# Attention scores computed per tile in node layout and transposed once per group, with the semaphores of PSUM bank 6 and the hT ring reworked

A Trainium2 kernel in raw Bass, reviewed for correctness before it was run.

## The reference

~~~python
import numpy as np
import jax
import jax.numpy as jnp
def _softmax(x, axis=-1):
    return jax.nn.softmax(x, axis=axis)
def _gelu(x):
    return jax.nn.gelu(x, approximate=True)
def _silu(x):
    return jax.nn.silu(x)
def _sigmoid(x):
    return jax.nn.sigmoid(x)
def _layernorm(x, axis=-1, eps=1e-05):
    m = jnp.mean(x, axis=axis, keepdims=True)
    v = jnp.var(x, axis=axis, keepdims=True)
    return (x - m) / jnp.sqrt(v + eps)
def _scatter_add(tgt, idx, src, axis=0):
    return tgt.at[idx].add(src)
def _segment_sum(src, seg, n):
    return jax.ops.segment_sum(src, seg, n)
kernel_name = 'mk_adj_preln_d2_adj_r2_f9cbfe'
def setup_inputs(seed: int=0):
    np.random.seed(seed)
    _w = jnp.asarray
    def _rec_inputs():
        import jax
        import jax.numpy as jnp
        _gk = jax.random.key(seed)
        x = -0.0002928 + 1 * jax.random.normal(jax.random.fold_in(_gk, 1), (2048, 512), jnp.float32)
        _w = (1.0 + jnp.arange(2048, dtype=jnp.float32)) ** (-0.5)
        _w = _w / _w.mean()
        _pij = jnp.clip(0.00195312 * _w[:, None] * _w[None, :], 0.0, 1.0)
        _a = jax.random.uniform(jax.random.fold_in(_gk, 2), (2048, 2048)) < _pij
        _af = _a.astype(jnp.float32)
        adj = _af
        return (x, adj)
    x, adj = _rec_inputs()
    def _L0_gnn_setup():
        import jax, jax.numpy as jnp
        import numpy as np
        N = 2048
        D_IN = 512
        H = 16
        DH = D_IN // H
        ALPHA = 0.2
        MASK_VAL = -65500.0
        key = jax.random.key(seed)
        ks = jax.random.split(key, 7)
        x = jax.random.normal(ks[0], (N, D_IN), dtype=jnp.float32)
        adj = jax.random.randint(ks[1], (N, N), 0, 2).astype(jnp.float32)
        s = 1.0 / np.sqrt(D_IN)
        W_seq = jax.random.normal(ks[2], (D_IN, D_IN), dtype=jnp.float32) * s
        a1 = jax.random.normal(ks[3], (DH,), dtype=jnp.float32) / np.sqrt(DH)
        a2 = jax.random.normal(ks[4], (DH,), dtype=jnp.float32) / np.sqrt(DH)
        W_out = jax.random.normal(ks[5], (D_IN, D_IN), dtype=jnp.float32) * s
        b_out = jax.random.normal(ks[6], (D_IN,), dtype=jnp.float32) * 0.01
        return {'x': x, 'adj': adj, 'W_seq': W_seq, 'a1': a1, 'a2': a2, 'W_out': W_out, 'b_out': b_out}
    _L0_gnn_all = _L0_gnn_setup()
    _L0_gnn_in = {k: v for k, v in _L0_gnn_all.items() if k in ('W_seq', 'a1', 'a2', 'W_out', 'b_out')}
    del _L0_gnn_all
    def _L1_gnn_setup():
        import jax, jax.numpy as jnp
        import numpy as np
        N = 4096
        D = 512
        def adjacent_mat(adj):
            adj = adj + jnp.eye(adj.shape[0], dtype=adj.dtype)
            deg = jnp.sum(adj, axis=1)
            dinv = jnp.where(deg > 0, deg ** (-0.5), 0.0).astype(adj.dtype)
            return dinv[:, None] * adj * dinv[None, :]
        key = jax.random.key(seed)
        k1, k2 = jax.random.split(key)
        x = jax.random.normal(k1, (N, D), dtype=jnp.float32)
        Coefficient2 = 1e-08 * jnp.ones((N, N), dtype=jnp.float32)
        A = jax.random.uniform(k2, (N, N), dtype=jnp.float32)
        return {'x': x, 'Coefficient2': Coefficient2, 'A': A}
    _L1_gnn_all = _L1_gnn_setup()
    _L1_gnn_in = {k: v for k, v in _L1_gnn_all.items() if k in ()}
    del _L1_gnn_all
    return {'x': x, 'adj': adj, 'L0_gnn_W_seq': _L0_gnn_in['W_seq'], 'L0_gnn_a1': _L0_gnn_in['a1'], 'L0_gnn_a2': _L0_gnn_in['a2'], 'L0_gnn_W_out': _L0_gnn_in['W_out'], 'L0_gnn_b_out': _L0_gnn_in['b_out']}
def reference(x, adj, L0_gnn_W_seq, L0_gnn_a1, L0_gnn_a2, L0_gnn_W_out, L0_gnn_b_out):
    import jax
    import jax.numpy as jnp
    def _L0_gnn_ref(x, adj, W_seq, a1, a2, W_out, b_out):
        import jax, jax.numpy as jnp
        import numpy as np
        N = 2048
        D_IN = 512
        H = 16
        DH = D_IN // H
        ALPHA = 0.2
        MASK_VAL = -65500.0
        seq = (x @ W_seq).reshape(N, H, DH)
        score1 = jnp.einsum('nhd,d->hn', seq, a1)
        score2 = jnp.einsum('nhd,d->hn', seq, a2)
        scores = score1[:, :, None] + score2[:, None, :]
        scores = jax.nn.leaky_relu(scores, negative_slope=ALPHA)
        scores = scores + (1.0 - adj)[None, :, :] * MASK_VAL
        attn = jax.nn.softmax(scores, axis=-1)
        hidden = jnp.einsum('hij,jhd->ihd', attn, seq).reshape(N, D_IN)
        hidden = hidden @ W_out + b_out
        return jax.nn.elu(hidden)
    def _L1_gnn_ref(x, Coefficient2, A):
        import jax, jax.numpy as jnp
        import numpy as np
        N = 4096
        D = 512
        def adjacent_mat(adj):
            adj = adj + jnp.eye(adj.shape[0], dtype=adj.dtype)
            deg = jnp.sum(adj, axis=1)
            dinv = jnp.where(deg > 0, deg ** (-0.5), 0.0).astype(adj.dtype)
            return dinv[:, None] * adj * dinv[None, :]
        A_c = jax.lax.stop_gradient(A)
        adj = adjacent_mat((A_c + A_c.T) * 0.5)
        y = Coefficient2 @ adj
        y = y @ x
        return y
    h = jnp.maximum(_layernorm(x, axis=-1), 0.0)
    x = x + _L0_gnn_ref(h, adj, L0_gnn_W_seq, L0_gnn_a1, L0_gnn_a2, L0_gnn_W_out, L0_gnn_b_out)
    h = jnp.maximum(_layernorm(x, axis=-1), 0.0)
    x = x + _L1_gnn_ref(h, adj, adj)
    return x
_drawn_inputs = setup_inputs
def setup_inputs(seed=0):
    import zlib
    import numpy as np
    out = dict(_drawn_inputs(seed))
    spreads = {}
    factors = {'L0_gnn_a1': 4.87, 'L0_gnn_b_out': 5.03}
    for name, (base, spread) in spreads.items():
        noise = np.random.default_rng([zlib.crc32(name.encode()), seed]).standard_normal(out[name].shape)
        drawn = base * np.exp(spread * noise) if base else spread * noise
        out[name] = jnp.asarray(drawn.astype(out[name].dtype))
    for name, factor in factors.items():
        out[name] = (out[name] * factor).astype(out[name].dtype)
    return out
~~~

## The kernel before

This version passed the check below.

Parts that the change does not touch are left out, as marked.

~~~python
from contextlib import ExitStack
import concourse.bass as bass
from concourse import mybir
P = 128
F32 = mybir.dt.float32
BF16 = mybir.dt.bfloat16
F16 = mybir.dt.float16
FP8 = mybir.dt.float8e4
U32 = mybir.dt.uint32
U8 = mybir.dt.uint8
ALU = mybir.AluOpType
ACT = mybir.ActivationFunctionType
AX_X = mybir.AxisListType.X
ds = bass.ds
class Semaphores:
    def __init__(self, sem):
        self.settled = sem("settled")
        self.w_in = sem("w_in")
        self.a_in = sem("a_in")
        self.x_first = sem("x_first")
        self.x_rest = sem("x_rest")
        self.adj_in0 = sem("adj_in0")
# ... lines 23 to 51 left out
        self.s12_ps = sem("s12_ps")
        self.s12_sb = sem("s12_sb")
        self.rows_sb = sem("rows_sb")
        self.rows_out = sem("rows_out")
# ... lines 56 to 118 left out
def gat_gcn(nc, x, adj, w_seq, a1, a2, w_out, b_out, out):
    N, D = x.shape
    DH = a1.shape[0]
    H = D // DH
    NT = N // P
    KC = D // P
    G = 4
    NG = NT // G
    HALF = N // 2
    TU = NT // 2
    CJ = 4
    NCH = NT // CJ
    NPART = 3
    W33 = DH + 1
    SLOT = H * W33
    ALPHA = 0.2
    EPS = 1e-5
    BIG = 2.0 ** 90
    TINY = 2.0 ** -50
    G_SCALE = 2.0 ** 10
    Z_SCALE = 2.0 ** 5
    LO_SCALE = 2.0 ** 11
    ONE8 = 0x38
    DVE_JT = ((3, 11), (3, 11))
    DVE_PER_HEAD = len(DVE_JT[0]) + len(DVE_JT[1])
    s1_dram = nc.dram_tensor("s1_rows", [H, N], F32, kind="Internal").ap()
    with ExitStack() as ctx:
        def sb(name, shape, dt):
            return ctx.enter_context(nc.sbuf_tensor(name, shape, dt))
        def sem(name):
            return ctx.enter_context(nc.semaphore(name))
        adj_t = sb("adj_t", [P, NT, N], FP8)
        adj_n = sb("adj_n", [P, NT, N], FP8)
        nodes = sb("nodes", [P, NT, SLOT], F32)
        wmat = sb("wmat", [P, KC, D], F32)
        masks = sb("masks", [P, 32768], FP8)
        small_bufs = sb("small_bufs", [P, 3 * N], BF16)
        rows = sb("rows", [P, 2, HALF], F32)
        work = sb("work", [P, 8192], F32)
        ident = sb("ident", [P, P], F32)
        ident_b = sb("ident_b", [P, P], BF16)
        ones_b = sb("ones_b", [P, P], BF16)
        zeros_b = sb("zeros_b", [P, NT], BF16)
        ones_p = sb("ones_p", [P, P], F32)
        ones_f = sb("ones_f", [2 * H, P], F32)
        a12 = sb("a12", [P, 2, DH], F32)
        w12 = sb("w12", [P, KC, 2 * H], F32)
        stats = sb("stats", [P, G, 6], F32)
        mv = sb("mv", [P, G, 2], F32)
        std = sb("std", [P, G], F32)
        rstd = sb("rstd", [P, NT], F32)
        nmr = sb("nmr", [P, NT], F32)
        rowsum = sb("rowsum", [P, NT], F32)
        empty = sb("empty", [P, NT], F32)
        colsum = sb("colsum", [P, NT], F32)
        dinv = sb("dinv", [P, NT], F32)
        dsum = sb("dsum", [P, NT], F32)
        st_grp = sb("st_grp", [2 * H, G * P], F32)
        s12 = sb("s12", [P, NT, 2 * H], F32)
        gmax = sb("gmax", [2 * H, NG], F32)
        smax = sb("smax", [2 * H, 1], F32)
        dmax = sb("dmax", [2 * H, 2 * H], F32)
        cmax = sb("cmax", [P, H], F32)
        tdiff = sb("tdiff", [P, NT, H], F32)
        tsum = sb("tsum", [P, NT, H], F32)
        tmin = sb("tmin", [P, NT, H], F32)
        v2 = sb("v2", [P, NT, 2, H], F32)
        u2 = sb("u2", [P, NT, 2, H], F32)
        n_empty = sb("n_empty", [P, 1], F32)
        kall = sb("kall", [P, NT, H], F32)
        nall = sb("nall", [P, NT, H], F32)
        s2cmp = sb("s2cmp", [P, NT, H], F32)
        kbias = sb("kbias", [P, 2, NT], F32)
        negs2 = sb("negs2", [P, 2, NT], F32)
        rden = sb("rden", [P, 2, TU], F32)
        x_slot = nodes[:, :, 0:D]
        seq = nodes[:, :, :].rearrange("p t (h c) -> p t h c", c=W33)
        stage = masks[:, :].bitcast(F32)
        adj_in = stage[:, 0:2 * N].rearrange("p (b n) -> p b n", b=2)
        adj_b = stage[:, 2 * N:3 * N].bitcast(BF16).rearrange("p (b n) -> p b n", b=2)
        h_buf = stage[:, 3 * N:3 * N + 2 * D].rearrange("p (b n) -> p b n", b=2)
        adj_t8 = adj_t[:, :, :].bitcast(U8)
        adj_n8 = adj_n[:, :, :].bitcast(U8)
        mM = masks[:, 0:16384].rearrange("p (c j i) -> p c j i", c=NCH, j=CJ)
        mN = masks[:, 16384:32768].rearrange("p (c j i) -> p c j i", c=NCH, j=CJ)
        g_parts = masks[:, :].bitcast(F16).rearrange("p (t s n) -> p t s n", s=2, n=D)
        wa_tmp = small_bufs[:, 0:2 * KC * D].bitcast(F32).rearrange("p (k h d) -> p k h d", k=KC, d=DH)
        s_buf = small_bufs[:, 0:2 * N].rearrange("p (b t i) -> p b t i", b=2, t=NT)
        a_buf = small_bufs[:, 0:N].bitcast(FP8).rearrange("p (b t i) -> p b t i", b=2, t=NT)
        z_tmp = small_bufs[:, 2 * N:2 * N + 4 * D].bitcast(F32).rearrange("p (b n) -> p b n", b=2)
        o_tmp = small_bufs[:, N:N + 4 * D].bitcast(F32).rearrange("p (b n) -> p b n", b=2)
        st_rows = rows[0:2 * H, :, :].rearrange("p b n -> p (b n)")
        hT = work[:, 0:KC * G * P].rearrange("p (k n) -> p k n", k=KC)
        VALS = NPART * NT * 2 * W33
        parts = work[:, 0:2 * VALS].rearrange("p (b q t s c) -> p b q t s c", b=2, q=NPART, t=NT, s=2)
# ... lines 214 to 226 left out
        ps = ctx.enter_context(nc.psum_tensor("ps", [P, 8, 512], F32))
        ps_adj = [ps[:, 4 + b, :].bitcast(BF16).rearrange("p (t i) -> p t i", i=P) for b in range(2)]
        acc = [ps[:, 4 * b:4 * b + 4, :].rearrange("p b (t c) -> p (b t) c", t=2) for b in range(2)]
        s = Semaphores(sem)
        def x_loads(t, b):
            return 8 * (t - b) + 16
        def settle(eng):
            eng.sem_inc(s.settled, 1)
        def start_rings(eng, *names):
            for name in names:
                eng.sem_inc(name, 2)
        block = ctx.enter_context(nc.Block())
        @block.sync
        def _(sp):
# ... lines 241 to 248 left out
            sp.dma_start(adj_in[:, 1, :], adj_tiles[1]).then_inc(s.adj_in1, 16)
            for g in range(2, NG):
                sp.dma_start(x_slot[:, g * G:(g + 1) * G, :], x_t[g]).then_inc(s.x_rest, 16)
            with sp.Fori(0, NT // 2 - 1) as i:
# ... lines 253 to 255 left out
                sp.dma_start(adj_in[:, 1, :], adj_tiles[ds(2 * i + 3, 1)].rearrange("a p n -> (a p) n")).then_inc(s.adj_in1, 16)
            sp.wait_ge(s.rows_sb, NG)
            sp.wait_ge(s.small, 1)
            sp.dma_start(s1_dram, st_rows[0:H, :]).then_inc(s.rows_out, 16)
# ... lines 260 to 275 left out
            with sp.Fori(0, NT // 2 - 1) as i:
# ... lines 277 to 279 left out
                sp.dma_start(xr[:, 1, :], x_tiles[ds(2 * i + 3, 1)].rearrange("a p n -> (a p) n")).then_inc(s.xr_in1, 16)
            sp.sem_inc(s.out_done0, 16)
            sp.sem_inc(s.out_done1, 16)
            out_tiles = out.rearrange("(t p) n -> t p n", p=P)
            with sp.Fori(0, NT // 2) as i:
# ... lines 285 to 291 left out
        def _(pool):
            nc.gpsimd.memset(ident[:, :], 0.0).then_inc(s.consts0, 1)
            nc.gpsimd.memset(ones_b[:, :], 1.0).then_inc(s.consts, 1)
            nc.gpsimd.memset(ones_f[:, :], 1.0).then_inc(s.consts, 1)
            nc.gpsimd.memset(ones_p[:, :], 1.0).then_inc(s.consts, 1)
            nc.gpsimd.memset(zeros_b[:, :], 0.0).then_inc(s.consts, 1)
            pool.wait_ge(s.consts0, 1)
            nc.gpsimd.affine_select(out=ident[:, :], in_=ident[:, :], compare_op=ALU.not_equal, fill=1.0, base=0,
                                    pattern=[[-1, P]], channel_multiplier=1).then_inc(s.consts, 1)
            pool.wait_ge(s.consts, 5)
            nc.gpsimd.tensor_copy(ident_b[:, :], ident[:, :]).then_inc(s.consts, 1)
            pool.wait_ge(s.w_in, 16)
            pool.wait_ge(s.a_in, 32)
# ... lines 305 to 353 left out
        def _(act):
# ... lines 355 to 360 left out
            def cast_adj(t, b):
                act.wait_ge(s.adj_in0 if b == 0 else s.adj_in1, x_loads(t, b))
                settle(act)
                nc.scalar.activation(adj_n8[:, ds(t, 1), :].rearrange("p a n -> p (a n)"), adj_in[:, b, :], ACT.Copy,
                                     scale=float(ONE8), accum_out=rowsum[:, ds(t, 1)]).then_inc(s.adj_cast, 1)
            def tiles(g, last):
                for k in range(G):
                    t = G * g + k
# ... lines 369 to 371 left out
                    if not (last and k >= G - 2):
# ... lines 373 to 375 left out
                        relu_tile(t + 2, b)
                    if k == 1 and not last:
                        sqrt_var(g + 1)
                    act.wait_ge(s.seq_ps, t + 1)
                    settle(act)
                    nc.scalar.activation(seq[:, ds(t, 1), :, 0:DH].rearrange("p a h c -> p (a h) c"),
                                         ps[:, 2 + b, :].rearrange("p (h c) -> p h c", c=DH), ACT.Copy)\
                        .then_inc(s.seq_sb, 1)
                    act.wait_ge(s.at_ps1, t + 3)
                    settle(act)
                    nc.scalar.activation(adj_t8[:, NT // 2:NT, ds(P * t, P)], ps_adj[1], ACT.Copy, scale=float(ONE8))\
                        .then_inc(s.at_sb1, 1)
# ... lines 388 to 392 left out
            cast_adj(0, 0)
            with act.Fori(0, NG - 1) as g:
                tiles(g, False)
            tiles(NG - 1, True)
            act.wait_ge(s.small, 4)
            nc.scalar.activation(v2[:, :, 0, :], tdiff[:, :, :], ACT.Exp).then_inc(s.v_ready, 1)
# ... lines 399 to 402 left out
            def unit(h, b, ih):
                act.wait_ge(s.row_in0 if ih == 0 else s.row_in1, 16 * h + 16)
                act.wait_ge(s.bias_ready, h + 1)
                for c in range(NCH):
                    act.wait_ge(s.mask_used, 2 * NCH * h + NCH * ih + c + 1)
                    settle(act)
                    todo = [k for k in range(CJ) if c * CJ + k not in DVE_JT[ih]]
                    for k in todo:
                        step = nc.scalar.activation(mM[:, c, k, :], rows[:, ih, :], ACT.Sigmoid,
# ... lines 412 to 420 left out
            for n in range(4):
                act.wait_ge(s.ne_ps, n + 1)
                nc.scalar.activation(ne_row[:, n * 512:(n + 1) * 512], ps[:, 4 + n, :], ACT.Copy, saturate=False).then_inc(s.ne_sb, 1)
            def pack_hidden(t, k):
                b = k % 2
                act.wait_ge(s.hid_ps, t + 1)
                settle(act)
                nc.scalar.activation(hid[:, b, :].rearrange("p (h c) -> p h c", c=DH),
                                     seq[:, ds(t, 1), :, 0:DH].rearrange("p a h c -> p (a h) c"), ACT.Copy)\
                    .then_inc(s.hid_cp, 1)
            def hidden_T(t, k):
                b = k % 2
                act.wait_ge(s.hid_ps, t + 3)
                act.wait_ge(s.o_ps, t + 1)
                nc.scalar.activation(hT2[:, b, :], ps[:, b, :], ACT.Copy).then_inc(s.hid_T, 1)
            def scaled_relu(t, b):
                act.wait_ge(s.glo, t + 1)
                settle(act)
                nc.scalar.activation(xb[:, b, :], x_slot[:, ds(t, 1), :].rearrange("p a n -> p (a n)"), ACT.Relu,
                                     bias=nmr[:, ds(t, 1)], scale=rstd[:, ds(t, 1)]).then_inc(s.xg_ready, 1)
            def sqrt2(g):
                act.wait_ge(s.ln2_var, g + 1)
                nc.scalar.activation(std[:, :], mv[:, :, 1], ACT.Sqrt).then_inc(s.ln2_std, 1)
            def out_group(g, first=False, last=False):
                for k in range(G):
                    b = k % 2
                    t = G * g + k
                    if not (last and k >= G - 2):
                        pack_hidden(t + 2, k)
                    if not (last and k == G - 1):
                        hidden_T(t + 1, k + 1)
                    if k == 0 and not first:
                        sqrt2(g - 1)
                    act.wait_ge(s.t_ready, t + 3)
                    nc.scalar.activation(nbuf[:, b, :], tbuf[:, b, :], ACT.Exp).then_inc(s.e_ready, 1)
                    if not first:
                        if k == 0:
                            act.wait_ge(s.ln2_ready, g)
# ... lines 459 to 464 left out
            out_group(0, first=True)
            with act.Fori(1, NG - 1) as g:
                out_group(g)
            out_group(NG - 1, last=True)
            sqrt2(NG - 1)
            act.wait_ge(s.ln2_ready, NG)
            for k in range(G):
                scaled_relu(NT - G + k, k % 2)
            with act.Fori(0, NT // 2) as i:
                for b in range(2):
                    t = 2 * i + b
                    act.wait_ge(s.z_ps, t + 3)
                    act.wait_ge(s.zlo, t + 1)
                    settle(act)
                    nc.scalar.activation(z_tmp[:, b, :], ps[:, b, :], ACT.Copy, scale=dsum[:, ds(t, 1)])\
                        .then_inc(s.z_cp, 1)
        @block.tensor
        def _(pe):
            def transpose_h(t, k):
                pe.wait_ge(s.h_ready, t + 1)
                for c in range(KC):
                    last = nc.tensor.transpose(ps[:, k % 2, c * P:(c + 1) * P], h_buf[:, k % 2, c * P:(c + 1) * P],
                                               ident[:, :])
                last.then_inc(s.hT_ps, 1)
            def tiles(g, last):
                for k in range(G):
                    t = G * g + k
                    b = k % 2
                    if not (last and k == G - 1):
                        transpose_h(t + 1, k + 1)
                    pe.wait_ge(s.hT_sb, t + 1)
                    pe.wait_ge(s.seq_sb, t + 1)
                    for c in range(KC):
                        mm = nc.tensor.matmul(ps[:, 2 + b, :], hT[:, c, k * P:(k + 1) * P], wmat[:, c, :],
                                              start=(c == 0), stop=(c == KC - 1))
                    mm.then_inc(s.seq_ps, 1)
                    if k == G - 1:
                        pe.wait_ge(s.wa_red, 2)
                        pe.wait_ge(s.s12_sb, g + 2)
                        for c in range(KC):
                            mm = nc.tensor.matmul(ps[0:2 * H, 6, :], w12[:, c, :], hT[:, c, :],
                                                  start=(c == 0), stop=(c == KC - 1))
                        mm.then_inc(s.sT_ps, 1)
                    pe.wait_ge(s.adj_filled, t + 1)
                    for half in range(2):
                        pe.wait_ge((s.at_sb0, s.at_sb1)[half], t + 2)
                        for j in range(NT // 2):
                            jt = half * (NT // 2) + j
                            tr = nc.tensor.transpose(ps_adj[half][:, j, :], adj_b[:, b, jt * P:(jt + 1) * P],
                                                     ident_b[:, :])
                        if half == 0:
                            tr.then_inc(s.at_ps0, 1)
                    tr.then_inc(s.at_ps1, 1)
                    for j in range(NT):
                        mm = nc.tensor.matmul(ps[:, 7, j:j + 1],
                                              adj_b[:, b, j * P:(j + 1) * P],
                                              ones_b[:, 0:1], start=False, stop=False, skip_group_check=True)
                    mm.then_inc(s.adj_read, 1)
                pe.wait_ge(s.sT_sb, g + 1)
                settle(pe)
                for k in range(G):
                    tr = nc.tensor.transpose(ps[:, 6, k * 2 * H:(k + 1) * 2 * H], st_grp[:, k * P:(k + 1) * P],
                                             ident[0:2 * H, 0:2 * H])
                tr.then_inc(s.s12_ps, 1)
            start_rings(pe, s.hT_ps, s.at_ps1, s.adj_read)
            pe.wait_ge(s.consts, 6)
            nc.tensor.matmul(ps[:, 7, 0:NT], ones_b[:, :], zeros_b[:, :], start=True, stop=False,
                             skip_group_check=True).then_inc(s.col_ps, 1)
            transpose_h(0, 0)
            pe.wait_ge(s.w_in, 16)
            with pe.Fori(0, NG - 1) as g:
                tiles(g, False)
            tiles(NG - 1, True)
            pe.wait_ge(s.small, 2)
            pe.wait_ge(s.s12_sb, NG + 2)
            nc.tensor.matmul(ps[:, 6, 0:H], ones_f[:, :], dmax[:, H:2 * H], start=True, stop=True)\
                .then_inc(s.cmax_ps, 1)
            nc.tensor.matmul(ps[:, 6, H:H + NT], ones_p[:, :], empty[:, :], start=True, stop=True)\
                .then_inc(s.ne_cnt, 1)
            pe.wait_ge(s.small, 3)
            pe.wait_ge(s.dinv_small, 2)
            pe.sem_inc(s.mask_used, NCH)
            pe.sem_inc(s.acc_free, 2)
            def unit(h, b, ih):
                u = 2 * h + ih
                pe.wait_ge(s.vals_ready, h + 1)
                pe.wait_ge(s.acc_free, u + 1)
                for c in range(NCH):
                    q = NCH * u + c
                    pe.wait_ge(s.m_ready, q + 1)
                    settle(pe)
                    for k in range(CJ):
                        jt = c * CJ + k
                        for side in range(2):
                            if k == 0 and side == 1:
                                pe.wait_ge(s.n_ready, q + 1)
                                settle(pe)
                            mask = mN if side else mM
                            for t in range(TU):
                                mm = nc.tensor.matmul(
                                    acc[ih][:, t, 0:NPART * 2 * W33].rearrange("p (q s c) -> p q s c", q=NPART, s=2)[:, :, side, :],
                                    mask[:, c, k, t * P:(t + 1) * P], halves[:, b, :, jt, side, :, 1],
                                    start=(jt == 0 and side == 0 and t % 2 == 0),
                                    stop=(jt == NT - 1), skip_group_check=True)
                    mm.then_inc(s.mask_used, 1)
            with pe.Fori(0, H // 2) as hp:
                for b in range(2):
                    for ih in range(2):
# ... lines 573 to 575 left out
            for n in range(4):
                nc.tensor.matmul(ps[:, 4 + n, :], ones_b[:, :],
                                 diag.rearrange("p t c -> p (t c)")[:, n * 512:(n + 1) * 512],
                                 start=True, stop=True).then_inc(s.ne_ps, 1)
            start_rings(pe, s.hid_ps, s.o_ps, s.z_ps, s.y_ps)
            pe.wait_ge(s.wo_in, 16)
            def transpose_hidden(t, k):
                pe.wait_ge(s.hid_cp, t + 1)
                pe.wait_ge(s.hid_T, t + 1)
                for c in range(KC):
                    tr = nc.tensor.transpose(ps[:, k % 2, c * P:(c + 1) * P], hid[:, k % 2, c * P:(c + 1) * P],
                                             ident[:, :])
                tr.then_inc(s.hid_ps, 1)
            def out_group(g, last):
                for k in range(G):
                    b = k % 2
                    t = G * g + k
                    if not (last and k == G - 1):
                        transpose_hidden(t + 1, k + 1)
                    pe.wait_ge(s.hid_T, t + 3)
                    pe.wait_ge(s.t_ready, t + 1)
                    for c in range(KC):
                        mm = nc.tensor.matmul(ps[:, 2 + b, :], hT2[:, b, c * P:(c + 1) * P], wmat[:, c, :],
                                              start=(c == 0), stop=(c == KC - 1))
                    mm.then_inc(s.o_ps, 1)
            transpose_hidden(0, 0)
            with pe.Fori(0, NG - 1) as g:
                out_group(g, False)
            out_group(NG - 1, True)
            with pe.Fori(0, NT // 2) as i:
                for b in range(2):
# ... lines 607 to 609 left out
                    for jt in range(NT):
                        pe.wait_ge(s.glo, jt + 3)
                        for part in range(2):
                            mm = nc.tensor.matmul(ps[:, b, :], s_buf[:, b, jt, :], g_parts[:, jt, part, :],
                                                  start=(jt == 0 and part == 0), stop=(jt == NT - 1 and part == 1))
                    mm.then_inc(s.z_ps, 1)
            with pe.Fori(0, NT // 2) as i:
                for b in range(2):
                    t = 2 * i + b
                    pe.wait_ge(s.a_ready, t + 1)
                    pe.wait_ge(s.y_sb, t + 1)
                    settle(pe)
                    for jt in range(NT):
                        pe.wait_ge(s.zlo, jt + 3)
                        for part in range(2):
                            mm = nc.tensor.matmul(ps[:, 2 + 2 * b + part, :], a_buf[:, b, jt, :],
                                                  z_parts[:, jt, part, :], start=(jt == 0), stop=(jt == NT - 1))
                    mm.then_inc(s.y_ps, 1)
        @block.vector
        def _(dve):
            def norm_stats(g):
                for k in range(G):
                    t = G * g + k
                    st = nc.vector.bn_stats(stats[:, k, :],
                                            x_slot[:, ds(t, 1), :].rearrange("p a n -> p (a n)"))
                st.then_inc(s.st_done, 1)
                dve.wait_ge(s.st_done, g + 1)
                settle(dve)
                for k in range(G):
                    ag = nc.vector.bn_aggr(mv[:, k, :], stats[:, k, :])
                ag.then_inc(s.ag_done, 1)
                dve.wait_ge(s.ag_done, g + 1)
                nc.vector.tensor_scalar(mv[:, :, 1], mv[:, :, 1], EPS, None, ALU.add).then_inc(s.var_ready, 1)
            def norm_scales(g):
                dve.wait_ge(s.std_ready, g + 1)
                settle(dve)
                nc.vector.reciprocal(rstd[:, ds(G * g, G)], std[:, :]).then_inc(s.rs_done, 1)
                dve.wait_ge(s.rs_done, g + 1)
                nc.vector.scalar_tensor_tensor(out=nmr[:, ds(G * g, G)], in0=mv[:, :, 0], scalar=-1.0,
                                               in1=rstd[:, ds(G * g, G)], op0=ALU.mult, op1=ALU.mult)\
                    .then_inc(s.ln_ready, 1)
            def copy_hT(t, k):
                dve.wait_ge(s.hT_ps, t + 3)
                nc.vector.tensor_copy(hT[:, :, (k % G) * P:(k % G + 1) * P],
                                      ps[:, k % 2, :].rearrange("p (c n) -> p c n", c=KC)).then_inc(s.hT_sb, 1)
            def fill_rows(t, b):
                dve.wait_ge(s.adj_cast, t + 1)
                nc.vector.tensor_scalar(empty[:, ds(t, 1)], rowsum[:, ds(t, 1)], 0.0, None, ALU.is_equal)\
                    .then_inc(s.empty_done, 1)
                dve.wait_ge(s.empty_done, t + 1)
                dve.wait_ge(s.adj_read, t + 1)
                nc.vector.tensor_scalar(adj_b[:, b, :], adj_n8[:, ds(t, 1), :].rearrange("p a n -> p (a n)"),
                                        1.0 / ONE8, empty[:, ds(t, 1)], ALU.mult, ALU.max).then_inc(s.adj_filled, 1)
            def sum_wa(n):
                dve.wait_ge(s.wa_mul, n + 1)
                nc.vector.reduce_sum(w12[:, :, n * H:(n + 1) * H], wa_tmp, AX_X).then_inc(s.wa_red, 1)
            def tiles(g, last, first=False):
                for k in range(G):
                    t = G * g + k
                    b = k % 2
                    if first and k < 2:
                        sum_wa(k)
                    if k == G - 1 and not last:
                        dve.wait_ge(s.sT_ps, g + 1)
                    if not (last and k == G - 1):
                        copy_hT(t + 1, k + 1)
                        fill_rows(t + 1, 1 - b)
                    if k == G - 1:
                        dve.wait_ge(s.sT_ps, g + 1)
                        nc.vector.tensor_copy(st_grp[:, :], ps[0:2 * H, 6, :]).then_inc(s.sT_sb, 1)
                        dve.wait_ge(s.sT_sb, g + 1)
                        nc.vector.tensor_scalar(st_rows[:, ds(G * P * g, G * P)].bitcast(U32), st_grp[:, :].bitcast(U32),
                                                0xFFFFFFFE, None, ALU.bitwise_and).then_inc(s.rows_sb, 1)
                        nc.vector.reduce_max(gmax[:, ds(g, 1)], st_grp[:, :], AX_X).then_inc(s.gmax_done, 1)
                    if k == 0 and not last:
                        norm_stats(g + 1)
                    if k == 1 and not last:
                        norm_scales(g + 1)
                    dve.wait_ge(s.at_ps0, t + 1)
                    nc.vector.tensor_scalar(adj_t8[:, 0:NT // 2, ds(P * t, P)], ps_adj[0], float(ONE8), None, ALU.mult)\
                        .then_inc(s.at_sb0, 1)
                dve.wait_ge(s.s12_ps, g + 1)
                nc.vector.tensor_copy(s12[:, ds(G * g, G), :],
                                      ps[:, 6, 0:G * 2 * H].rearrange("p (t c) -> p t c", t=G)).then_inc(s.s12_sb, 1)
            start_rings(dve, s.at_sb0, s.s12_sb)
            dve.wait_ge(s.x_first, 16)
            norm_stats(0)
            norm_scales(0)
            copy_hT(0, 0)
            fill_rows(0, 0)
            dve.wait_ge(s.x_rest, 16 * (NG - 1))
            tiles(0, False, first=True)
            with dve.Fori(1, NG - 1) as g:
                tiles(g, False)
            tiles(NG - 1, True)
            dve.wait_ge(s.gmax_done, NG)
            nc.vector.reduce_max(smax[:, :], gmax[:, :], AX_X).then_inc(s.small, 1)
            dve.wait_ge(s.s12_sb, NG + 2)
            nc.vector.tensor_scalar(s2cmp[:, :, :], s12[:, :, H:2 * H], TINY, None, ALU.add).then_inc(s.cmp_ready, 1)
            dve.wait_ge(s.small, 1)
            nc.vector.tensor_scalar(dmax[:, :], ident[0:2 * H, 0:2 * H], smax[:, 0:1], None, ALU.mult)\
                .then_inc(s.small, 1)
            dve.wait_ge(s.cmp_ready, 1)
            nc.vector.tensor_scalar(s2cmp[:, :, :].bitcast(U32), s2cmp[:, :, :].bitcast(U32), 1, None, ALU.bitwise_or)\
                .then_inc(s.cmp_ready, 1)
            dve.wait_ge(s.cmp_ready, 2)
            nc.vector.tensor_scalar(kall[:, :, :], s2cmp[:, :, :], BIG, None, ALU.mult).then_inc(s.all_ready, 1)
            nc.vector.tensor_scalar(nall[:, :, :], s2cmp[:, :, :], -1.0, None, ALU.mult).then_inc(s.all_ready, 1)
            dve.wait_ge(s.cmax_ps, 1)
            dve.wait_ge(s.ne_cnt, 1)
            nc.vector.tensor_copy(cmax[:, :], ps[:, 6, 0:H]).then_inc(s.small, 1)
            dve.wait_ge(s.small, 3)
            c_all = cmax[:, :].unsqueeze(1).broadcast_to([P, NT, H])
            nc.vector.tensor_tensor(tdiff[:, :, :], s12[:, :, H:2 * H], c_all, ALU.subtract).then_inc(s.small, 1)
            nc.vector.tensor_tensor(tsum[:, :, :], s12[:, :, 0:H], c_all, ALU.add).then_inc(s.small, 1)
            def head_scalars(h, b):
                nc.vector.tensor_copy(kbias[:, b, :], kall[:, :, ds(h, 1)].rearrange("p t a -> p (t a)"))
                nc.vector.tensor_copy(negs2[:, b, :], nall[:, :, ds(h, 1)].rearrange("p t a -> p (t a)"))\
                    .then_inc(s.bias_ready, 1)
            def head_values(h, b):
                for side in range(2):
                    last = nc.vector.tensor_tensor(
                        parts[:, b, 0, :, side, :], seq[:, :, ds(h, 1), :].rearrange("p t a c -> p t (a c)"),
                        v2[:, :, side, ds(h, 1)].broadcast_to([P, NT, W33]), ALU.mult)
                last.then_inc(s.prep, 1)
            def head_rest(h, b, part):
                dve.wait_ge(s.prep, 2 * h + part)
                op = nc.vector.tensor_tensor(parts[:, b, part, :, :, :], parts[:, b, part - 1, :, :, :],
                                             halves[:, b, part - 1, :, :, :, 1], ALU.subtract)
                op.then_inc(s.prep if part == 1 else s.vals_ready, 1)
            dve.wait_ge(s.all_ready, 2)
# ... lines 741 to 750 left out
            head_rest(0, 0, 2)
            nc.vector.reduce_sum(n_empty[:, :], ps[:, 6, H:H + NT], AX_X).then_inc(s.dinv_small, 1)
            dve.wait_ge(s.dinv_small, 1)
            dve.wait_ge(s.adj_read, NT + 2)
            nc.vector.tensor_scalar(colsum[:, :], ps[:, 7, 0:NT], n_empty[:, 0:1], None, ALU.subtract)\
                .then_inc(s.dinv_small, 1)
            dve.wait_ge(s.dinv_small, 2)
# ... lines 758 to 760 left out
            nc.vector.tensor_scalar(colsum[:, :], colsum[:, :], 0.5, 1.0, ALU.mult, ALU.add).then_inc(s.dinv_small, 1)
            def unit(h, b, ih, u, first, last):
                def step(c):
                    if any(c * CJ <= j < (c + 1) * CJ for j in DVE_JT[ih]):
                        dve.wait_ge(s.mask_used, NCH * u + c + 1)
                        settle(dve)
                    for j in DVE_JT[ih]:
                        if c * CJ <= j < (c + 1) * CJ:
# ... lines 769 to 774 left out
                for c in range(NCH):
                    q = NCH * u + c
                    adj_c = adj_t[:, c * CJ:(c + 1) * CJ, ih * HALF:(ih + 1) * HALF].bitcast(U32)
                    done = sum(j < (c + 1) * CJ for j in DVE_JT[ih])
                    if not (isinstance(before, int) and before + done == 0):
                        dve.wait_ge(s.m_dve, before + done)
                    dve.wait_ge(s.steps, q + 1)
# ... lines 782 to 786 left out
                    nc.vector.tensor_tensor(mN[:, c, :, :].bitcast(U32), mM[:, c, :, :].bitcast(U32), adj_c,
                                            ALU.bitwise_xor).then_inc(s.n_ready, 1)
                    if ih == 0 and c == 1 and not last:
                        dve.wait_ge(s.mask_used, NCH * (u + 1))
                        dve.wait_ge(s.vals_ready, h + 1)
                        settle(dve)
                        head_values(h + 1, 1 - b)
                    if ih == 0 and c == 2 and not last:
                        head_rest(h + 1, 1 - b, 1)
                    if ih == 0 and c == 3 and not last:
                        head_rest(h + 1, 1 - b, 2)
                    if ih == 1 and c == 0 and not last:
                        head_scalars(h + 1, 1 - b)
                    if c == 0 and not (first and b == 0):
                        divide_unit(u - 2, ih)
                if not (first and b == 0 and ih == 0):
                    reduce_unit(u - 1, 1 - ih)
            def reduce_unit(u, ih):
                dve.wait_ge(s.mask_used, NCH * (u + 2))
                if not isinstance(u, int) or u > 0:
                    dve.wait_ge(s.hidden_ready, u)
                nc.vector.reduce_sum(red[:, ih, :, :, :].rearrange("p t s c -> p t (s c)"),
                                     acc[ih][:, :, 0:NPART * 2 * W33].rearrange("p t (q c) -> p t c q", q=NPART),
                                     AX_X).then_inc(s.acc_free, 1)
            def divide_unit(u, ih):
                dve.wait_ge(s.summed, u + 1)
                nc.vector.reciprocal(rden[:, ih, :], fin[:, :, DH]).then_inc(s.recip, 1)
            def pair_of_heads(hp, first=False, last=False):
                for b in range(2):
                    for ih in range(2):
                        unit(2 * hp + b, b, ih, 4 * hp + 2 * b + ih, first, last and b == 1)
            pair_of_heads(0, first=True)
            with dve.Fori(1, H // 2 - 1) as hp:
                pair_of_heads(hp)
            pair_of_heads(H // 2 - 1, last=True)
            U = 2 * H
            divide_unit(U - 2, 0)
# ... lines 824 to 854 left out
            def out_group(g, first=False):
                for k in range(G):
                    b = k % 2
                    t = G * g + k
                    dve.wait_ge(s.o_ps, t + 3)
                    nc.vector.tensor_tensor(tbuf[:, b, :], ps[:, 2 + b, :], b_row, ALU.add).then_inc(s.t_ready, 1)
                    if k == 0 and not first:
                        norm2_scales(g - 1)
# ... lines 863 to 942 left out
_INS = ["x", "adj", "L0_gnn_W_seq", "L0_gnn_a1", "L0_gnn_a2", "L0_gnn_W_out", "L0_gnn_b_out"]
def kernel(**inputs):
# ... lines 945 to 949 left out
    for name in _INS:
        a = np.ascontiguousarray(inputs[name])
        arrays[f"in_{name}"] = a
        args.append(nc.dram_tensor(f"in_{name}", a.shape, mybir.dt.from_np(a.dtype), kind="ExternalInput").ap())
    out = nc.dram_tensor("out", inputs["x"].shape, F32, kind="ExternalOutput").ap()
# ... lines 955 to 958 left out
~~~

## The change

The change computes both attention scores of each 128-node tile directly in node layout. It multiplies that tile's `hT` block by `w12` right after the tile's seq matmul. Once per group of four tiles the result is copied to `s_grp` and `s12`, and four transposes then produce the row layout for `st_grp`. This spreads the score work over the tiles and removes the wide matmul and the transposes from the group's end. `s12_ps` now also frees slots of `hT`, and `sT_sb` frees PSUM bank 6.

~~~diff
--- before.py
+++ after.py
@@ -173,8 +173,9 @@
         colsum = sb("colsum", [P, NT], F32)
         dinv = sb("dinv", [P, NT], F32)
         dsum = sb("dsum", [P, NT], F32)
         st_grp = sb("st_grp", [2 * H, G * P], F32)
+        s_grp = sb("s_grp", [P, G, 2 * H], F32)
         s12 = sb("s12", [P, NT, 2 * H], F32)
         gmax = sb("gmax", [2 * H, NG], F32)
         smax = sb("smax", [2 * H, 1], F32)
         dmax = sb("dmax", [2 * H, 2 * H], F32)
@@ -497,15 +498,16 @@
                     for c in range(KC):
                         mm = nc.tensor.matmul(ps[:, 2 + b, :], hT[:, c, k * P:(k + 1) * P], wmat[:, c, :],
                                               start=(c == 0), stop=(c == KC - 1))
                     mm.then_inc(s.seq_ps, 1)
-                    if k == G - 1:
+                    if k == 0:
                         pe.wait_ge(s.wa_red, 2)
-                        pe.wait_ge(s.s12_sb, g + 2)
-                        for c in range(KC):
-                            mm = nc.tensor.matmul(ps[0:2 * H, 6, :], w12[:, c, :], hT[:, c, :],
-                                                  start=(c == 0), stop=(c == KC - 1))
-                        mm.then_inc(s.sT_ps, 1)
+                        pe.wait_ge(s.sT_sb, g + 2)
+                        settle(pe)
+                    for c in range(KC):
+                        mm = nc.tensor.matmul(ps[:, 6, k * 2 * H:(k + 1) * 2 * H], hT[:, c, k * P:(k + 1) * P],
+                                              w12[:, c, :], start=(c == 0), stop=(c == KC - 1))
+                    mm.then_inc(s.s12_ps, 1)
                     pe.wait_ge(s.adj_filled, t + 1)
                     for half in range(2):
                         pe.wait_ge((s.at_sb0, s.at_sb1)[half], t + 2)
                         for j in range(NT // 2):
@@ -513,21 +515,23 @@
                             tr = nc.tensor.transpose(ps_adj[half][:, j, :], adj_b[:, b, jt * P:(jt + 1) * P],
                                                      ident_b[:, :])
                         if half == 0:
                             tr.then_inc(s.at_ps0, 1)
+                        if half == 0 and k == G - 1:
+                            pe.wait_ge(s.s12_sb, 2 * g + 2)
+                            settle(pe)
+                            for n in range(G):
+                                st = nc.tensor.transpose(ps[0:2 * H, 6, n * P:(n + 1) * P], s_grp[:, n, :],
+                                                         ident[:, :])
+                            st.then_inc(s.sT_ps, 1)
                     tr.then_inc(s.at_ps1, 1)
                     for j in range(NT):
                         mm = nc.tensor.matmul(ps[:, 7, j:j + 1],
                                               adj_b[:, b, j * P:(j + 1) * P],
                                               ones_b[:, 0:1], start=False, stop=False, skip_group_check=True)
                     mm.then_inc(s.adj_read, 1)
-                pe.wait_ge(s.sT_sb, g + 1)
-                settle(pe)
-                for k in range(G):
-                    tr = nc.tensor.transpose(ps[:, 6, k * 2 * H:(k + 1) * 2 * H], st_grp[:, k * P:(k + 1) * P],
-                                             ident[0:2 * H, 0:2 * H])
-                tr.then_inc(s.s12_ps, 1)
             start_rings(pe, s.hT_ps, s.at_ps1, s.adj_read)
+            pe.sem_inc(s.s12_ps, G)
             pe.wait_ge(s.consts, 6)
             nc.tensor.matmul(ps[:, 7, 0:NT], ones_b[:, :], zeros_b[:, :], start=True, stop=False,
                              skip_group_check=True).then_inc(s.col_ps, 1)
             transpose_h(0, 0)
@@ -535,9 +539,8 @@
             with pe.Fori(0, NG - 1) as g:
                 tiles(g, False)
             tiles(NG - 1, True)
             pe.wait_ge(s.small, 2)
-            pe.wait_ge(s.s12_sb, NG + 2)
             nc.tensor.matmul(ps[:, 6, 0:H], ones_f[:, :], dmax[:, H:2 * H], start=True, stop=True)\
                 .then_inc(s.cmax_ps, 1)
             nc.tensor.matmul(ps[:, 6, H:H + NT], ones_p[:, :], empty[:, :], start=True, stop=True)\
                 .then_inc(s.ne_cnt, 1)
@@ -668,17 +671,24 @@
                     t = G * g + k
                     b = k % 2
                     if first and k < 2:
                         sum_wa(k)
-                    if k == G - 1 and not last:
-                        dve.wait_ge(s.sT_ps, g + 1)
                     if not (last and k == G - 1):
+                        dve.wait_ge(s.s12_ps, t + 2)
+                        settle(dve)
                         copy_hT(t + 1, k + 1)
                         fill_rows(t + 1, 1 - b)
                     if k == G - 1:
+                        dve.wait_ge(s.s12_ps, G * (g + 2))
+                        settle(dve)
+                        nc.vector.tensor_copy(s_grp[:, :, :], ps[:, 6, 0:G * 2 * H].rearrange("p (t c) -> p t c", t=G))\
+                            .then_inc(s.s12_sb, 1)
+                        nc.vector.tensor_copy(s12[:, ds(G * g, G), :],
+                                              ps[:, 6, 0:G * 2 * H].rearrange("p (t c) -> p t c", t=G))\
+                            .then_inc(s.s12_sb, 1)
                         dve.wait_ge(s.sT_ps, g + 1)
                         nc.vector.tensor_copy(st_grp[:, :], ps[0:2 * H, 6, :]).then_inc(s.sT_sb, 1)
-                        dve.wait_ge(s.sT_sb, g + 1)
+                        dve.wait_ge(s.sT_sb, g + 2)
                         nc.vector.tensor_scalar(st_rows[:, ds(G * P * g, G * P)].bitcast(U32), st_grp[:, :].bitcast(U32),
                                                 0xFFFFFFFE, None, ALU.bitwise_and).then_inc(s.rows_sb, 1)
                         nc.vector.reduce_max(gmax[:, ds(g, 1)], st_grp[:, :], AX_X).then_inc(s.gmax_done, 1)
                     if k == 0 and not last:
@@ -687,12 +697,10 @@
                         norm_scales(g + 1)
                     dve.wait_ge(s.at_ps0, t + 1)
                     nc.vector.tensor_scalar(adj_t8[:, 0:NT // 2, ds(P * t, P)], ps_adj[0], float(ONE8), None, ALU.mult)\
                         .then_inc(s.at_sb0, 1)
-                dve.wait_ge(s.s12_ps, g + 1)
-                nc.vector.tensor_copy(s12[:, ds(G * g, G), :],
-                                      ps[:, 6, 0:G * 2 * H].rearrange("p (t c) -> p t c", t=G)).then_inc(s.s12_sb, 1)
-            start_rings(dve, s.at_sb0, s.s12_sb)
+            start_rings(dve, s.at_sb0)
+            dve.sem_inc(s.sT_sb, 1)
             dve.wait_ge(s.x_first, 16)
             norm_stats(0)
             norm_scales(0)
             copy_hT(0, 0)
@@ -703,9 +711,9 @@
                 tiles(g, False)
             tiles(NG - 1, True)
             dve.wait_ge(s.gmax_done, NG)
             nc.vector.reduce_max(smax[:, :], gmax[:, :], AX_X).then_inc(s.small, 1)
-            dve.wait_ge(s.s12_sb, NG + 2)
+            dve.wait_ge(s.s12_sb, 2 * NG)
             nc.vector.tensor_scalar(s2cmp[:, :, :], s12[:, :, H:2 * H], TINY, None, ALU.add).then_inc(s.cmp_ready, 1)
             dve.wait_ge(s.small, 1)
             nc.vector.tensor_scalar(dmax[:, :], ident[0:2 * H, 0:2 * H], smax[:, 0:1], None, ALU.mult)\
                 .then_inc(s.small, 1)
~~~

## The check

The check is the build for the chip, then a run in the instruction-level simulator with its race detector on. The run must end, and the outputs must be finite and agree with the reference within bounds. The ways it can end:

A. it passes
B. a data race: two accesses to the same memory (SBUF, PSUM or DRAM) that nothing orders, a PSUM bank conflict among them
C. a semaphore race: a wait that different increments can meet, or an increment or clear that is not ordered with a wait and can change what the wait sees
D. deadlock or hang: instructions wait on each other for ever, whether the build finds the cycle, the simulator stops, or the run times out
E. NaN or inf turns up in an output or on the way
F. wrong values: finite, but they differ from the reference by more than the check allows
G. a read of memory that was never written or still holds another tile's data, or an access out of bounds
H. the build refuses the kernel: no space, an operand or instruction that the hardware rules do not allow, or a check of the builder such as low-precision accumulation
I. the chip stops the program with an error

## The review, before the run

**Order of waits in group 0 (least trust).** The wait for the weight products moved from `k == G - 1` to `k == 0`. On tile 0, PE runs `transpose_h(1, 1)` and the seq matmul, then reaches `pe.wait_ge(s.wa_red, 2)`. Only afterwards does it transpose the adjacency and raise `at_ps0`.

On DVE, `wa_red` is raised by `sum_wa(k)` under `if first and k < 2`, so the second increment belongs to trip k = 1. Trip k = 0 ends with `dve.wait_ge(s.at_ps0, t + 1)`, which at t = 0 needs one increment of `at_ps0`. In the code shown, `at_ps0` has no starting value: PE's `start_rings` names only `hT_ps`, `at_ps1` and `adj_read`.

So PE holds `wa_red` = 1 and needs 2, while DVE holds `at_ps0` = 0 and needs 1. Each increment sits behind the other engine's wait. In the old code PE needed `wa_red` only on tile 3, long after DVE's k = 1.

**Count of `sT_sb`.** The start value is `dve.sem_inc(s.sT_sb, 1)`, and each group's `st_grp` copy adds 1. DVE's own `dve.wait_ge(s.sT_sb, g + 2)` after the copy of group g is consistent: 1 + (g + 1).

PE uses the same number at the head of group g, `pe.wait_ge(s.sT_sb, g + 2)`. There only groups 0 to g-1 can have been copied, so the value is 1 + g. At g = 0 it needs 2 and finds 1. The missing increment follows `sT_ps`, which PE raises on tile 3 of the same group. The old `s12_sb, g + 2` matched a start of 2 from `start_rings`; the start is now 1 and the wait value was kept.

No hidden increment can rescue this. The old DVE wait `sT_sb, g + 1` ordered the copy before its own readers, so it relied on a start of zero. Freeing bank 6 needs `g + 1`. This is a second, independent stop, reached even if `sum_wa(1)` came earlier.

**Checked and sound:**
- hT ring: `s12_ps` starts at G = 4, so tile t-3 done gives t + 2. That matches `dve.wait_ge(s.s12_ps, t + 2)` before `copy_hT(t + 1, k + 1)`. The seq matmul precedes the score matmul on PE, so it is covered too.
- Group completion: `G * (g + 2)` equals 4 + 4(g + 1).
- `s12_sb`: there is no start value and two increments per group. `2 * g + 2` on PE and `2 * NG` on DVE both require both bank-6 copies. This also orders the reads of bank 6 before the transposes overwrite it.
- At k = 3, `at_ps0` rises before PE waits for `s12_sb`, and DVE waits for `at_ps0` only after its score copies. There is no cycle there.
- `s_grp` reuse: the next group's copy follows that group's score matmuls, which follow the transposes in PE order.
- cmax matmul: dropping the `s12_sb` wait is covered by `small` ≥ 2, since DVE waits `s12_sb` before that step.
- PSUM flags: each tile's `start=(c == 0)` clears written-bits over the bank, as the Trainium skill's PSUM page says, but not data. Earlier tiles' groups are complete, so their values survive.
- Shapes: [128, 32] transposes into [32, 128], and four fill 512 fp32 columns, one bank. The contraction is the same as before.
- Space: `s_grp` adds 512 bytes per partition. The listed tensors come to about 212,360 bytes against roughly 212,992 usable by the SBUF page. This is tight but fits if the hidden lines there are only views, as the surrounding code suggests.

**First failure.** Nothing reached before tile 0's wait looks racy. `s12_ps` already holds 4 when DVE asks for 2, and the tile 0 and tile 1 loads and transposes keep their old order. With PE and DVE stopped, the run cannot end.

Chances: A 1%, B 1%, C 1%, D 94%, E 0.3%, F 0.5%, G 0.2%, H 1.7%, I 0.3%.

Forecast: D

## The result

The version deadlocked.

~~~text
DeadlockException: Deadlock detected!
simulate(): machine quiescent with 8 timeline(s) still parked — deadlock:
  core 0 I-1156: parked on SemWait { wait: SyncWait { sync_type: semaphore, id: 110, ant_name: Some("wa_red"), wait_mode: sem_ge_imm, wait_value: Some(2), wait_reg: None }, receive_overhead_ns: 12 }
  core 0 I-206: parked on SemWait { wait: SyncWait { sync_type: semaphore, id: 117, ant_name: Some("h_ready"), wait_mode: sem_ge_imm, wait_value: Some(16), wait_reg: None }, receive_overhead_ns: 35 }
  core 0 I-209: parked on DeviceAcquire { device: Engine { engine: Pool, component: WAIT_STAGE }, role: OTHER, parts: DeviceParts { mask: 65535, mode: 0 } }
  core 0 I-3148: parked on SemWait { wait: SyncWait { sync_type: semaphore, id: 126, ant_name: Some("at_ps0"), wait_mode: sem_ge_imm, wait_value: Some(1), wait_reg: None }, receive_overhead_ns: 7 }
  core 0 I-3150: parked on DeviceAcquire { device: Engine { engine: DVE, component: WAIT_STAGE }, role: OTHER, parts: DeviceParts { mask: 65535, mode: 0 } }
  core 0 I-3152: parked on DeviceAcquire { device: Engine { engine: DVE, component: WAIT_STAGE }, role: OTHER, parts: DeviceParts { mask: 65535, mode: 0 } }
  core 0 I-4521: parked on SemWait { wait: SyncWait { sync_type: semaphore, id: 123, ant_name: Some("adj_cast"), wait_mode: sem_ge_reg, wait_value: None, wait_reg: Some("SP_tmp_68") }, receive_overhead_ns: 0 }
  core 0 I-493: parked on SemWait { wait: SyncWait { sync_type: semaphore, id: 127, ant_name: Some("at_ps1"), wait_mode: sem_ge_reg, wait_value: None, wait_reg: Some("Activation_tmp_464") }, receive_overhead_ns: 4 }
  Core 0: PE waits for DVE, DVE waits for PE.
  The program has branches, so an instruction said to be still to come may never run.
  Core 0: PE is stuck at I-1156 (RegisterAlu, just before kernel.py:507): wa_red (Sem110) is 1 and must be >= 2. DVE I-3150 (TensorReduce, kernel.py:668) would add 1, but comes 1 instruction after I-3148, where DVE is stuck.
  Core 0: DVE is stuck at I-3148 (TensorScalarPtr, kernel.py:699): at_ps0 (Sem126) is 0 and must be >= 1. PE I-1172 (Matmult, kernel.py:515) would add 1, but comes 14 instructions after I-1156, where PE is stuck; 7 more instructions would add to it.
  Core 0: PL is stuck at I-206 (Memset, kernel.py:313): h_ready (Sem117) is 3 and must be >= 16. ACT I-482 (Activation, kernel.py:360) adds 1 on each pass of its loop, and ACT is stuck in that loop at I-493; 5 more instructions would add to it.
[cut]
~~~

## The repair

A later version passed the same check. Against the failing version:

~~~diff
--- before.py
+++ after.py
@@ -488,31 +488,33 @@
                                                ident[:, :])
                 last.then_inc(s.hT_ps, 1)
             def tiles(g, last):
                 for k in range(G):
                     t = G * g + k
                     b = k % 2
                     if not (last and k == G - 1):
                         transpose_h(t + 1, k + 1)
                     pe.wait_ge(s.hT_sb, t + 1)
+                    if k == G - 1:
+                        pe.wait_ge(s.wa_red, 2)
+                        pe.wait_ge(s.sT_sb, g + 1)
+                        settle(pe)
+                        for n in range(G):
+                            for c in range(KC):
+                                mm = nc.tensor.matmul(ps[:, 6, n * 2 * H:(n + 1) * 2 * H],
+                                                      hT[:, c, n * P:(n + 1) * P], w12[:, c, :],
+                                                      start=(c == 0), stop=(c == KC - 1))
+                        mm.then_inc(s.s12_ps, 1)
                     pe.wait_ge(s.seq_sb, t + 1)
                     for c in range(KC):
                         mm = nc.tensor.matmul(ps[:, 2 + b, :], hT[:, c, k * P:(k + 1) * P], wmat[:, c, :],
                                               start=(c == 0), stop=(c == KC - 1))
                     mm.then_inc(s.seq_ps, 1)
-                    if k == 0:
-                        pe.wait_ge(s.wa_red, 2)
-                        pe.wait_ge(s.sT_sb, g + 2)
-                        settle(pe)
-                    for c in range(KC):
-                        mm = nc.tensor.matmul(ps[:, 6, k * 2 * H:(k + 1) * 2 * H], hT[:, c, k * P:(k + 1) * P],
-                                              w12[:, c, :], start=(c == 0), stop=(c == KC - 1))
-                    mm.then_inc(s.s12_ps, 1)
                     pe.wait_ge(s.adj_filled, t + 1)
                     for half in range(2):
                         pe.wait_ge((s.at_sb0, s.at_sb1)[half], t + 2)
                         for j in range(NT // 2):
                             jt = half * (NT // 2) + j
                             tr = nc.tensor.transpose(ps_adj[half][:, j, :], adj_b[:, b, jt * P:(jt + 1) * P],
                                                      ident_b[:, :])
                         if half == 0:
                             tr.then_inc(s.at_ps0, 1)
@@ -524,19 +526,18 @@
                                                          ident[:, :])
                             st.then_inc(s.sT_ps, 1)
                     tr.then_inc(s.at_ps1, 1)
                     for j in range(NT):
                         mm = nc.tensor.matmul(ps[:, 7, j:j + 1],
                                               adj_b[:, b, j * P:(j + 1) * P],
                                               ones_b[:, 0:1], start=False, stop=False, skip_group_check=True)
                     mm.then_inc(s.adj_read, 1)
             start_rings(pe, s.hT_ps, s.at_ps1, s.adj_read)
-            pe.sem_inc(s.s12_ps, G)
             pe.wait_ge(s.consts, 6)
             nc.tensor.matmul(ps[:, 7, 0:NT], ones_b[:, :], zeros_b[:, :], start=True, stop=False,
                              skip_group_check=True).then_inc(s.col_ps, 1)
             transpose_h(0, 0)
             pe.wait_ge(s.w_in, 16)
             with pe.Fori(0, NG - 1) as g:
                 tiles(g, False)
             tiles(NG - 1, True)
             pe.wait_ge(s.small, 2)
@@ -667,24 +668,26 @@
                 dve.wait_ge(s.wa_mul, n + 1)
                 nc.vector.reduce_sum(w12[:, :, n * H:(n + 1) * H], wa_tmp, AX_X).then_inc(s.wa_red, 1)
             def tiles(g, last, first=False):
                 for k in range(G):
                     t = G * g + k
                     b = k % 2
                     if first and k < 2:
                         sum_wa(k)
                     if not (last and k == G - 1):
-                        dve.wait_ge(s.s12_ps, t + 2)
-                        settle(dve)
+                        if k == G - 1:
+                            dve.wait_ge(s.s12_ps, g + 1)
+                            dve.wait_ge(s.seq_ps, t)
+                            settle(dve)
                         copy_hT(t + 1, k + 1)
                         fill_rows(t + 1, 1 - b)
                     if k == G - 1:
-                        dve.wait_ge(s.s12_ps, G * (g + 2))
+                        dve.wait_ge(s.s12_ps, g + 1)
                         settle(dve)
                         nc.vector.tensor_copy(s_grp[:, :, :], ps[:, 6, 0:G * 2 * H].rearrange("p (t c) -> p t c", t=G))\
                             .then_inc(s.s12_sb, 1)
                         nc.vector.tensor_copy(s12[:, ds(G * g, G), :],
                                               ps[:, 6, 0:G * 2 * H].rearrange("p (t c) -> p t c", t=G))\
                             .then_inc(s.s12_sb, 1)
                         dve.wait_ge(s.sT_ps, g + 1)
                         nc.vector.tensor_copy(st_grp[:, :], ps[0:2 * H, 6, :]).then_inc(s.sT_sb, 1)
                         dve.wait_ge(s.sT_sb, g + 2)
~~~

## Which parts matter

Each of these was run through the same check:

- the repair without its part at lines 533 to 533 (from `pe.sem_inc(s.s12_ps, G)`) of the failing version: failed with a data race ("RaceCondition: Single-core race (core 0) / WRITE(work) without proper synchronization with prior op READ(work) which is PE instruction #130, but this WRITE is only synchronized with PE instructions through #129. / Prior Instruction I-1298 :  PE Matmult out=[dt.float32@ps_set+3072:[[4096, 128], [1, 32]]] in=[dt.float32@w12_set:[[128, 128], [1, 32]], dt.float32@work_set:[[8192, 128], [1, 128]]] start_tensor_calc=True stop_tensor_calc=False tile_size=(128, 128) tile_position=(0, 0) ")
- only the part of the repair at lines 497 to 497 (from `pe.wait_ge(s.seq_sb, t + 1)`) of the failing version: deadlocked, as before
- only the part of the repair at lines 502 to 509 (from `if k == 0:`) of the failing version: deadlocked, as before
- only the part of the repair at lines 533 to 533 (from `pe.sem_inc(s.s12_ps, G)`) of the failing version: deadlocked, as before
- only the part of the repair at lines 676 to 677 (from `dve.wait_ge(s.s12_ps, t + 2)`) of the failing version: deadlocked, as before
- only the part of the repair at lines 681 to 681 (from `dve.wait_ge(s.s12_ps, G * (g + 2))`) of the failing version: deadlocked, as before

## Why

**The fault.** The change moved PE's wait for the score weights to the first tile of each group:

`if k == 0:` / `pe.wait_ge(s.wa_red, 2)`

On tile 0, PE's order is `transpose_h(1, 1)`, the seq matmul, this wait, the score matmuls, and then the first half of the adjacency transposes, which ends in `tr.then_inc(s.at_ps0, 1)`.

DVE's order in `tiles(0, False, first=True)` is as follows. Trip k = 0 runs `sum_wa(0)`, which brings `wa_red` to 1, then `copy_hT`, `fill_rows` and `norm_stats`. It ends with `dve.wait_ge(s.at_ps0, t + 1)`, which asks for 1. Only trip k = 1 runs `sum_wa(1)`, which would bring `wa_red` to 2.

PE therefore waits for a `wa_red` increment that lies behind DVE's wait. DVE waits for an `at_ps0` increment that lies behind PE's wait. The message gives the same values: `wa_red` "is 1 and must be >= 2", and `at_ps0` "is 0 and must be >= 1". The stuck ACT, SP and Pool waits follow from this. ACT needs `at_ps1` from PE, SP needs `adj_cast` from ACT, and Pool needs `h_ready` from ACT.

Before the change PE asked for `wa_red` only at `k == G - 1`, after it had raised `at_ps0` for tiles 0 to 2, so DVE could get to `sum_wa(1)`.

**A second stop behind it (not run).** PE's next line is `pe.wait_ge(s.sT_sb, g + 2)`. `sT_sb` starts at 1 and gains 1 per group, after the `sT_ps` that PE raises at k = 3 of the same group. At g = 0 the wait needs 2 and can find only 1.

**The repair.** The new block at line 497 puts both waits and all four tiles' score matmuls at `k == G - 1`. By then `sum_wa(1)` can run, since tile 0's `at_ps0` has been raised. The block also asks for `sT_sb, g + 1`, which the start value meets at g = 0. Lines 502 to 509 must go as well. The insertion alone and the removal alone each still deadlocked. The removal takes the cycle out, but on its own it leaves PE with nothing that raises `s12_ps` per tile or group, so by the code DVE would stop at tile 3, needing 5 and finding 4. The insertion supplies those matmuls and a safe place for the waits. The two without the other parts were not run; by arithmetic DVE's old `G * (g + 2)` would need 8 at g = 0 and find 5.

The parts at 533, 676 and 681 do not touch the original cycle, and each alone still deadlocked. They fit DVE's waits to the new count of `s12_ps`, which is one per group with no start value.

Line 533 is still needed. With the start of 4 left in, `dve.wait_ge(s.s12_ps, g + 1)` asks for at most 4 and passes at once in every group. `copy_hT` can then overwrite slot 0 of `hT` while the score matmul of n = 0 reads it. The run without this part reports exactly such a race on `work`, against a PE Matmult that reads `w12_set` and writes at `ps_set+3072`, which is column 0 of bank 6. That run had also got past the deadlock.

**What is not settled.** There is no leave-one-out run for 497, 502, 676 or 681. By arithmetic, the old `t + 2` would need 2 from a count of 0 at tile 0 and would hang. The added `dve.wait_ge(s.seq_ps, t)` looks redundant, because `copy_hT`'s `hT_ps` wait and PE's order already cover those matmuls (not run). The reports of the "deadlocked, as before" runs are not printed, so their exact stopping points are unknown. A smaller fix is plausible: call both `sum_wa` in trip k = 0 and wait for `sT_sb, g + 1` (not run).

## On a chip

The chip would hang too, since PE and DVE would each wait for an increment that lies behind the other's wait, and the run would end in an execution timeout. This rests on the order of the code and on the Trainium skill's page on debugging hangs, which names unsatisfiable semaphore waits as a cause; no chip run is shown.

## The review in hindsight

The review was right, in both letter and cause. The deciding step was to place the waits and increments of both engines in order for tile 0: "Each increment sits behind the other engine's wait." It gave the values `wa_red` = 1 against 2 and `at_ps0` = 0 against 1, and the tool printed the same numbers.

It got there by asking what a wait moved from the fourth tile to the first would need at that earlier moment. It then noticed that `sum_wa(k)` is spread over two trips of DVE's loop. It also checked that `at_ps0` has no starting value in the code shown.

Its second finding, the `sT_sb` count, was hidden behind the first stop, so no run shows it alone. The repair's `g + 1` agrees with it. Its close call on SBUF space did no harm, since the kernel was built and simulated. No real flaw stands out.

## What to carry to other kernels

When a wait moves earlier in a loop body, find the trip in which the other engine makes each increment it needs, and list every wait that engine meets before that point. Do this for the first trip with the real starting values, because work done only once, such as a weight reduction spread over two trips, may not be finished yet. When the counting unit of a semaphore changes, for example from per tile to per group, change its start value and all its waits together: a leftover start value can let waits pass too early, and in the run that kept it here, a cured deadlock became a data race.
